# A change to a kernel

A Trainium2 kernel in raw Bass for eight cores. Each change is traced through the code before it is run; then its result is given, and at the end why.

## The inputs

From the reference program:

~~~python
kernel_name = 'mk_sandwich_d1_jaxref_2048_504ff4'
def setup_inputs(seed: int = 0):
    np.random.seed(seed)
    _w = jnp.asarray
    def _L0_attn_setup():
        import jax, jax.numpy as jnp
        import numpy as np
        NUM_HEADS = 16
        def _l2_normalize_complex(z):
            n = jnp.sqrt(jnp.sum(jnp.abs(z) ** 2, axis=-1, keepdims=True))
            return z / n
        key = jax.random.key(seed)
        k1, k2, k3, k4 = jax.random.split(key, 4)
        B, S, D = (4, 4096, 2048)
        scale = 1.0 / np.sqrt(D)
        return {'x': jax.random.normal(k1, (B, S, D), dtype=jnp.float32), 'W_q': jax.random.normal(k2, (D, D), dtype=jnp.float32) * scale, 'W_kv': jax.random.normal(k3, (D, D), dtype=jnp.float32) * scale, 'W_o': jax.random.normal(k4, (D, D), dtype=jnp.float32) * scale}
    _L0_attn_in = _L0_attn_setup()
    def _L0_ffn_setup():
        import jax, jax.numpy as jnp
        import numpy as np
        K = 2
        SCALING = 16.0 / 16.0
        key = jax.random.key(seed)
        ks = jax.random.split(key, 7)
        B, T, D, O, E, R = (2, 4096, 2048, 2048, 8, 16)
        return {'x': jax.random.normal(ks[0], (B, T, D), dtype=jnp.float32), 'W': jax.random.normal(ks[1], (O, D), dtype=jnp.float32) * (1.0 / np.sqrt(D)), 'b': jax.random.normal(ks[2], (O,), dtype=jnp.float32) * 0.02, 'lora_A': jax.random.normal(ks[3], (E, R, D), dtype=jnp.float32) * (1.0 / np.sqrt(D)), 'lora_B': jax.random.normal(ks[4], (E, O, R), dtype=jnp.float32) * 0.02, 'gate_w': jax.random.normal(ks[5], (E, D), dtype=jnp.float32) * 0.02, 'gate_b': jax.random.normal(ks[6], (E,), dtype=jnp.float32) * 0.02}
    _L0_ffn_in = _L0_ffn_setup()
    _d = {
        "L0_attn_x": _L0_attn_in["x"],
        "L0_attn_W_q": _L0_attn_in["W_q"],
        "L0_attn_W_kv": _L0_attn_in["W_kv"],
        "L0_attn_W_o": _L0_attn_in["W_o"],
        "L0_ffn_W": _L0_ffn_in["W"],
        "L0_ffn_b": _L0_ffn_in["b"],
        "L0_ffn_lora_A": _L0_ffn_in["lora_A"],
        "L0_ffn_lora_B": _L0_ffn_in["lora_B"],
        "L0_ffn_gate_w": _L0_ffn_in["gate_w"],
        "L0_ffn_gate_b": _L0_ffn_in["gate_b"],
    }
    _x0 = _d["L0_attn_x"]
    _d["L0_attn_x"] = jax.random.normal(jax.random.fold_in(jax.random.key(seed), 1), (8, 2048, 2048), dtype=_x0.dtype)
    del _x0
    return _d
~~~

## The kernel

This version passes the check below. Parts that the changes do not touch are left out, as marked.

~~~python
import numpy as np
import ml_dtypes
import concourse.bass as bass
import concourse.mybir as mybir
from concourse.bass_utils import run_bass_kernel_spmd
F32 = mybir.dt.float32
BF16 = mybir.dt.bfloat16
AF = mybir.ActivationFunctionType
ALU = mybir.AluOpType
D = 2048
S = 2048
NT = 16
HD = 128
NCH = 16
NSET = 16
EPS = 1e-5
NCORES = 8
BF = ml_dtypes.bfloat16
def _host_consts():
    j = np.arange(HD)
    f = np.arange(64)
    ang = 2.0 * np.pi * (np.outer(f, j) % HD) / HD
    alt = np.where(j % 2 == 0, 1.0, -1.0)
    fwd = np.zeros((HD, HD))
    fwd[:64] = np.cos(ang) / 8.0
    fwd[64:] = -np.sin(ang) / 8.0
    fwd[0] = (1.0 + alt) / 16.0
    fwd[64] = (1.0 - alt) / 16.0
    inv = np.zeros((HD, HD))
    inv[:, :64] = np.cos(ang).T / 128.0
    inv[:, 64:] = -np.sin(ang).T / 128.0
    inv[:, 0] = (1.0 + alt) / 256.0
    inv[:, 64] = (1.0 - alt) / 256.0
    bones = np.zeros((HD, HD))
    bones[:64, :64] = 1.0
    bones[64:, 64:] = 1.0
    sgn = -np.ones((HD, 1), dtype=np.float32)
    sgn[0] = 1.0
    sgn[64] = 1.0
    return dict(phit=np.ascontiguousarray(fwd.T).astype(BF), psi=inv.astype(BF),
                bones=bones.astype(BF), ident=np.eye(HD).astype(BF), sgn=sgn)
def slot_of(s, b):
    return 2 * b + s if s < 2 else 8 + 4 * (s - 2) + b
SLOTS = [(i % 2, i // 2) for i in range(8)] + [(s, b) for s in range(2, NSET) for b in range(4)]
LAST = len(SLOTS) - 1
NPART = [8, 8, 8, 4]
def fold_w_at(s, a):
    if s < 3:
        return 8 * s + 4 * a
    if s < 11:
        return 24 + 16 * (s - 3) + 4 * a
    return 152 + 8 * (s - 11) + 4 * a
def fold_o_at(h):
    return 24 + 16 * (h // 2) + 8 + 4 * (h % 2)
FIRST_FOLDS = [4, 5, 6, 7, 0, 1, 2, 3, 4, 5, 6, 7, 4, 5, 6, 7]
NFOLD = 192
def fold_bank(n):
    return FIRST_FOLDS[n] if n < 16 else 4 + n % 3
def fold_before(n):
    for m in range(n - 1, -1, -1):
        if fold_bank(m) == fold_bank(n):
            return m
    return None
def by_dve(n):
    return n < 24 and n % 2 == 1
def copied_act(n):
    return n // 2 + 1 if n < 24 else n - 11
def copied_dve(n):
    return (n + 1) // 2
def raw_slot_w(s, a):
    return 2 * s + a if s < 2 else a
def raw_count_w(s):
    return 1 if s < 2 else s
def ybank(t, nn):
    return 2 * ((2 * t + nn // 2) % 3) + nn % 2
def fbank(t, nn):
    return 2 * ((2 * (NT + t) + nn // 2) % 3) + nn % 2
def build_nc():
    nc = bass.Bass("TRN2", target_bir_lowering=False,
                   dynamic_dma_scratch_size=16384)
    xt_d = nc.dram_tensor("xt", [4, 128, 8192], F32, kind="ExternalInput")
    x_d = nc.dram_tensor("x", [S, D], F32, kind="ExternalInput")
    wq_d = nc.dram_tensor("wq", [D, D], F32, kind="ExternalInput")
    wkv_d = nc.dram_tensor("wkv", [D, D], F32, kind="ExternalInput")
    wot_d = nc.dram_tensor("wot", [D, D], F32, kind="ExternalInput")
    wt_d = nc.dram_tensor("wt", [D, D], F32, kind="ExternalInput")
    agw_d = nc.dram_tensor("agw", [128, NCH * 136], F32, kind="ExternalInput")
    bbt_d = nc.dram_tensor("bbt", [128, D], F32, kind="ExternalInput")
    bias_d = nc.dram_tensor("bias", [128, D], F32, kind="ExternalInput")
    gb_d = nc.dram_tensor("gb", [128, 8], F32, kind="ExternalInput")
    phit_d = nc.dram_tensor("phit", [HD, HD], BF16, kind="ExternalInput")
    psi_d = nc.dram_tensor("psi", [HD, HD], BF16, kind="ExternalInput")
    bones_d = nc.dram_tensor("bones", [HD, HD], BF16, kind="ExternalInput")
    ident_d = nc.dram_tensor("ident", [HD, HD], BF16, kind="ExternalInput")
    sgn_d = nc.dram_tensor("sgn", [HD, 1], F32, kind="ExternalInput")
    x1s_d = nc.dram_tensor("x1s", [S, D], BF16, kind="Internal")
    wos_d = nc.dram_tensor("wos", [128, 4 * 8192], BF16, kind="Internal")
    out_d = nc.dram_tensor("out", [S, D], F32, kind="ExternalOutput")
    XT = nc.alloc_sbuf_tensor("XT", [128, 32768], BF16)
    VH = nc.alloc_sbuf_tensor("VH", [128, 32768], BF16)
    WK = nc.alloc_sbuf_tensor("WK", [128, 39936], BF16)
    XTF = XT.bitcast(F32)
    WKF = WK.bitcast(F32)
    PHIT = nc.alloc_sbuf_tensor("PHIT", [HD, HD], BF16)
    PSI = nc.alloc_sbuf_tensor("PSI", [HD, HD], BF16)
    BONES = nc.alloc_sbuf_tensor("BONES", [HD, HD], BF16)
    IDENT = nc.alloc_sbuf_tensor("IDENT", [HD, HD], BF16)
    SM = nc.alloc_sbuf_tensor("SM", [128, 144], F32)
    RAW = [WK[:, i * 2048:(i + 1) * 2048] for i in range(4)]
    WF = [WK[:, 8192 + i * 4096:8192 + (i + 1) * 4096] for i in range(3)]
    KT = WK[:, 20480:24576]
    QT = WK[:, 24576:28672]
    KT2 = VH[:, 10 * 2048:12 * 2048]
    KC = WK[:, 28672:32768]
    SQ2 = [WK[:, 32768 + i * 1536:32768 + i * 1536 + 1024] for i in range(2)]
    SQS = [WK[:, 33792 + i * 1536:33792 + i * 1536 + 512] for i in range(2)]
    LNT = [WKF[:, 17920 + i * 512:17920 + (i + 1) * 512] for i in range(2)]
    INV = [WK[:, 37888 + i * 512:37888 + (i + 1) * 512] for i in range(2)]
    T1A = VH[:, 14 * 2048:16 * 2048]
    T1B = WK[:, 0:4096]
    STG = [VH[:, 12 * 2048:13 * 2048], VH[:, 13 * 2048:14 * 2048]]
    AGW = WK[:, 28672:30848]
    BBT = WK[:, 30848:32896]
    X = [WK[:, 32896:34944], WK[:, 34944:36992]]
    XN = WK[:, 36992:39040]
    XAS = [WK[:, 39040 + i * 128:39040 + (i + 1) * 128] for i in range(2)]
    XAST = [WK[:, 39296 + i * 128:39296 + (i + 1) * 128] for i in range(2)]
    BIAS = XTF[:, 2048:4096]
    X1R = [XT[:, 8192 + i * 2048:8192 + (i + 1) * 2048] for i in range(3)]
    Y = [XTF[:, 7168 + i * 2048:7168 + (i + 1) * 2048] for i in range(3)]
    def wchunk(c, lo, hi):
        base = WK if c < 14 else XT
        off = c * 2048 if c < 14 else (c - 14) * 2048
        return base[:, off + lo:off + hi]
    SGN = SM[:, 0:1]
    EPSC = SM[:, 1:2]
    ZERO = SM[:, 2:3]
    SUM = [SM[:, 3 + i:4 + i] for i in range(2)]
    NMEAN = [SM[:, 5 + i:6 + i] for i in range(2)]
    ST = SM[:, 8:32]
    MV = SM[:, 32:34]
    LV = SM[:, 34:35]
    RS = SM[:, 35:36]
    NMR = SM[:, 36:37]
# ... lines 145 to 148 left out
    GBB = SM[:, 72:80]
    LG = SM[:, 80:88]
    M8 = SM[:, 88:96]
    EX = SM[:, 96:104]
    W8 = SM[:, 104:112]
    NM1 = SM[:, 112:113]
    GS = SM[:, 113:114]
    GR = SM[:, 114:115]
    PS = nc.alloc_psum_tensor("PS", [128, 4096], F32)
    PSB = PS.bitcast(BF16)
    def bank(b, lo=0, hi=512):
        return PS[:, b * 512 + lo:b * 512 + hi]
    def spec(s):
        if s == 2:
            return KT2
        return KT if s % 2 == 0 else QT
    def spec_block(s, b):
        return spec(s).rearrange("p (r t) -> p r t", r=2)[:, :, b * 512:(b + 1) * 512]
    def sem(name):
        return nc.alloc_semaphore(name)
    d_phit, d_bones, d_sgn = sem("d_phit"), sem("d_bones"), sem("d_sgn")
    d_psi, d_ident, d_gb = sem("d_psi"), sem("d_ident"), sem("d_gb")
    d_raw = [sem("d_raw%d" % i) for i in range(4)]
    d_xt = [[sem("d_xt%d_%d" % (b, k)) for k in range(NPART[b])] for b in range(4)]
    d_stg = [[sem("d_stg%d%d" % (i, r)) for r in range(2)] for i in range(2)]
    d_wo = [sem("d_wo%d" % i) for i in range(4)]
    d_x = [sem("d_x%d" % i) for i in range(2)]
    d_w = [sem("d_w%d" % i) for i in range(16)]
    d_agw, d_bbt, d_bias = sem("d_agw"), sem("d_bbt"), sem("d_bias")
    d_x1s = [sem("d_x1s%d" % i) for i in range(2)]
    d_x1r = [sem("d_x1r%d" % i) for i in range(3)]
    d_out = [sem("d_out%d" % i) for i in range(3)]
    d_fin = [sem("d_fin%d" % i) for i in range(4)]
    folded = sem("pe_folded")
    projected = sem("pe_projected")
    normed = sem("pe_normed")
    multiplied = sem("pe_multiplied")
    headed = sem("pe_headed")
    turned = sem("pe_turned")
    transposed = sem("pe_transposed")
    fed = sem("pe_fed")
    summed = sem("act_summed")
    copied_a = sem("act_copied")
    evacuated = sem("act_evacuated")
    logged = sem("act_logged")
    inverted = sem("act_inverted")
    rstd_y = sem("act_rstd_y")
    rstd_x = sem("act_rstd_x")
    rstd_f = sem("act_rstd_f")
    exped = sem("act_exped")
    xnt_copied = sem("act_xnt_copied")
    turned_out = sem("act_turned_out")
    shifted = sem("act_shifted")
    eps_set = sem("dve_eps_set")
    centered = sem("dve_centered")
    copied_d = sem("dve_copied")
    squared = sem("dve_squared")
    scaled = sem("dve_scaled")
    scanned = sem("dve_scanned")
    qt_used = sem("dve_qt_used")
    vh_made = sem("dve_vh_made")
    var_y = sem("dve_var_y")
    x1_half = sem("dve_x1_half")
    var_x = sem("dve_var_x")
    xn_made = sem("dve_xn_made")
    maxed = sem("dve_maxed")
    gated = sem("dve_gated")
    added = sem("dve_added")
    var_f = sem("dve_var_f")
    nmr_made = sem("dve_nmr_made")
    finished = sem("dve_finished")
    def gpsimd_program(e):
        def load_w(s, a):
            i = raw_slot_w(s, a)
            if s == 2:
                e.wait_ge(folded, fold_w_at(0, a) + 4)
            elif s > 2:
                e.wait_ge(folded, fold_w_at(s - 1, a) + 4)
            src = wkv_d if s % 2 == 0 else wq_d
            h = 2 * (s // 2) + a
            e.dma_start(RAW[i], src.ap()[h * 128:(h + 1) * 128, :]).then_inc(d_raw[i], 16)
        def load_o(h):
            i = 2 + h % 2
            e.wait_ge(folded, fold_w_at(1, h) + 4 if h < 2 else fold_o_at(h - 2) + 4)
            e.dma_start(RAW[i], wot_d.ap()[h * 128:(h + 1) * 128, :]).then_inc(d_raw[i], 16)
        def load_xt(b):
            w = 8192 // NPART[b]
            for k in range(NPART[b]):
                e.dma_start(XT[:, b * 8192 + k * w:b * 8192 + (k + 1) * w],
                            xt_d.ap()[b, :, k * w:(k + 1) * w]).then_inc(d_xt[b][k], 16)
        for s in range(2):
            for a in range(2):
# ... lines 241 to 256 left out
        e.wait_ge(vh_made, 16)
        e.wait_ge(projected, LAST + 1)
        e.wait_ge(normed, LAST + 1)
        e.wait_ge(inverted, LAST + 1)
        for t in range(2):
            e.dma_start(X[t], x_d.ap()[t * 128:(t + 1) * 128, :]).then_inc(d_x[t], 16)
        for t in range(1, NT):
            if t < 15:
                e.dma_start(wchunk(t - 1, 0, 2048),
                            wt_d.ap()[(t - 1) * 128:t * 128, :]).then_inc(d_w[t - 1], 16)
            if t == 14:
                e.dma_start(AGW, agw_d.ap()).then_inc(d_agw, 16)
            if t == 15:
                e.dma_start(BBT, bbt_d.ap()).then_inc(d_bbt, 16)
                e.wait_ge(multiplied, 4 * 15 + 1)
                for c in (14, 15):
                    e.dma_start(wchunk(c, 0, 2048),
                                wt_d.ap()[c * 128:(c + 1) * 128, :]).then_inc(d_w[c], 16)
            if t + 1 < NT:
                u = t + 1
                e.wait_ge(d_x1s[u % 2], 16 * (u // 2))
                e.wait_ge(xn_made, u - 1)
                e.dma_start(X[u % 2], x_d.ap()[u * 128:(u + 1) * 128, :]).then_inc(d_x[u % 2], 16)
    def sync_program(e):
        e.dma_start(PHIT[:, :], phit_d.ap()).then_inc(d_phit, 16)
        e.dma_start(BONES[:, :], bones_d.ap()).then_inc(d_bones, 16)
        e.wait_ge(d_xt[0][NPART[0] - 1], 16)
        e.dma_start(SGN, sgn_d.ap()).then_inc(d_sgn, 16)
        e.dma_start(PSI[:, :], psi_d.ap()).then_inc(d_psi, 16)
        e.dma_start(IDENT[:, :], ident_d.ap()).then_inc(d_ident, 16)
        e.dma_start(GBB, gb_d.ap()).then_inc(d_gb, 16)
        for h in range(16):
            p, a = h // 2, h % 2
            e.wait_ge(copied_a, copied_act(fold_o_at(h) + 3))
            dst = wos_d.ap().rearrange("q (n c i) -> q n c i", n=4, c=16)
            src = STG[a].rearrange("q (n i) -> q n i", n=4)
            for r in range(2):
                e.dma_start(dst[a * 64:(a + 1) * 64, :, 2 * p + r, :],
                            src[r * 64:(r + 1) * 64]).then_inc(d_stg[a][r], 16)
        for a in range(2):
            for r in range(2):
                e.wait_ge(d_stg[a][r], 16 * 8)
        for nn in range(4):
            e.wait_ge(projected, slot_of(15, nn) + 1)
            e.dma_start(XT[:, nn * 8192:(nn + 1) * 8192],
                        wos_d.ap()[:, nn * 8192:(nn + 1) * 8192]).then_inc(d_wo[nn], 16)
        def load_x1(t):
            e.wait_ge(d_x1s[t % 2], 16 * (t // 2 + 1))
            if t >= 3:
                e.wait_ge(finished, t - 2)
            e.dma_start(X1R[t % 3], x1s_d.ap()[t * 128:(t + 1) * 128, :]).then_inc(d_x1r[t % 3], 16)
        for t in range(NT):
            if t == 15:
                e.wait_ge(multiplied, 4 * 15 + 1)
                e.dma_start(BIAS, bias_d.ap()).then_inc(d_bias, 16)
                e.wait_ge(multiplied, 4 * 15 + 2)
                for k in range(3):
                    load_x1(k)
            e.wait_ge(x1_half, 2 * t + 2)
            e.dma_start(x1s_d.ap()[t * 128:(t + 1) * 128, :], X[t % 2]).then_inc(d_x1s[t % 2], 16)
        for t in range(NT - 1):
            e.wait_ge(finished, t + 1)
            e.dma_start(out_d.ap()[t * 128:(t + 1) * 128, :], Y[t % 3]).then_inc(d_out[t % 3], 16)
            if t + 3 < NT:
                load_x1(t + 3)
        for ch in range(4):
            cs = slice(ch * 512, (ch + 1) * 512)
            e.wait_ge(finished, 16 + ch)
            e.dma_start(out_d.ap()[15 * 128:16 * 128, cs], Y[0][:, cs]).then_inc(d_fin[ch], 16)
        for k in range(3):
            e.wait_ge(d_out[k], 16 * 5)
        for ch in range(4):
            e.wait_ge(d_fin[ch], 16)
    def scalar_program(e):
        def sum_raw(s, a):
            i = raw_slot_w(s, a)
            e.wait_ge(d_raw[i], 16 * raw_count_w(s))
            k = 2 * s + a
            e.activation(RAW[i], RAW[i], AF.Identity, accum_out=SUM[k % 2]).then_inc(summed, 1)
        def copy_w(s, a, g):
            n = fold_w_at(s, a) + g
            e.wait_ge(folded, n + 1)
            if s >= 3 and g == 0:
                e.wait_ge(projected, slot_of(s - 3, 3) + 1)
            src = bank(fold_bank(n)).rearrange("p (c r f) -> p c r f", c=4, r=2)
            dst = WF[s % 3].rearrange("p (c r a f) -> p c r a f", c=16, r=2, a=2)[:, 4 * g:4 * g + 4, :, a, :]
            e.activation(dst, src, AF.Identity).then_inc(copied_a, 1)
        def copy_o(h, nn):
            n = fold_o_at(h) + nn
            e.wait_ge(folded, n + 1)
            if h >= 2 and nn == 0:
                for r in range(2):
                    e.wait_ge(d_stg[h % 2][r], 16 * (h // 2))
            e.activation(STG[h % 2][:, nn * 512:(nn + 1) * 512], bank(fold_bank(n)),
                         AF.Identity).then_inc(copied_a, 1)
        def evacuate(i):
            s, b = SLOTS[i]
            bk = 2 * (i % 2)
            e.wait_ge(projected, i + 1)
            if b == 0 and s >= 4 and s % 2 == 0:
                e.wait_ge(scanned, s // 2)
            if b == 0 and s >= 3 and s % 2 == 1:
                e.wait_ge(qt_used, s // 2)
            e.activation(spec_block(s, b), PS[:, bk * 512:(bk + 2) * 512].rearrange("p (r t) -> p r t", r=2),
                         AF.Identity).then_inc(evacuated, 1)
        def invert(i):
            e.wait_ge(normed, i + 1)
            e.activation(LNT[i % 2], bank(7), AF.Ln).then_inc(logged, 1)
            e.drain()
            if i >= 2:
                e.wait_ge(scaled, i - 1)
            e.activation(INV[i % 2], LNT[i % 2], AF.Exp, scale=-0.5).then_inc(inverted, 1)
# ... lines 369 to 398 left out
        for i, (s, b) in enumerate(SLOTS):
# ... lines 400 to 403 left out
            if b >= 2 and s <= 9:
# ... lines 405 to 411 left out
                copy_o(h, 3)
            elif fold and i == 8:
                copy_w(s + 1, b, 0)
                sum_raw(s + 1, 1)
# ... lines 416 to 418 left out
                copy_w(s + 1, b, 3)
            elif fold:
                copy_w(s + 1, b, 0)
                copy_w(s + 1, b, 1)
# ... lines 423 to 426 left out
                copy_w(s + 1, b, 3)
            else:
                if b == 3 and s + 2 < NSET:
                    sum_raw(s + 2, 0)
                invert(i - 1)
        evacuate(LAST)
        invert(LAST)
        def copy_xnt(t):
            for half in range(2):
                e.wait_ge(transposed, 2 * t + half + 1)
                dst = VH.rearrange("p (c n) -> p c n", c=16)[:, 8 * half:8 * half + 8, t * 128:(t + 1) * 128]
                src = PSB[:, (6 + half) * 1024:(7 + half) * 1024].rearrange("p (c n) -> p c n", c=8)
                e.activation(dst, src, AF.Identity).then_inc(xnt_copied, 1)
        for t in range(NT):
            e.wait_ge(var_y, t + 1)
            e.activation(LV, MV[:, 1:2], AF.Ln, bias=EPSC)
            e.drain()
            e.activation(RS, LV, AF.Exp, scale=-0.5).then_inc(rstd_y, 1)
            e.wait_ge(var_x, t + 1)
            e.activation(LV3, MV3[:, 1:2], AF.Ln, bias=EPSC)
            e.drain()
            e.activation(RS3, LV3, AF.Exp, scale=-0.5).then_inc(rstd_x, 1)
            if t < 15:
                copy_xnt(t)
        def gate(t):
            e.wait_ge(maxed, t + 1)
            e.activation(EX, LG, AF.Exp, bias=NM1).then_inc(exped, 1)
        def turn(t):
            e.wait_ge(turned, t + 1)
            if t >= 2:
                e.wait_ge(fed, 4 * (t - 2) + 4)
            e.activation(XAST[t % 2], PSB[:, 7 * 1024:7 * 1024 + 128], AF.Identity).then_inc(turned_out, 1)
        def rstd(t):
            e.wait_ge(var_f, t + 1)
            e.activation(LV, MV[:, 1:2], AF.Ln, bias=EPSC)
            e.drain()
            e.activation(RS, LV, AF.Exp, scale=-0.5).then_inc(rstd_f, 1)
        gate(0)
        turn(0)
        copy_xnt(15)
        for t in range(NT):
            if t + 1 < NT:
                gate(t + 1)
                turn(t + 1)
            rstd(t)
        e.wait_ge(nmr_made, 1)
        e.wait_ge(d_x1r[0], 16 * 6)
        for ch in range(1, 4):
            cs = slice(ch * 512, (ch + 1) * 512)
            e.activation(X1R[0][:, cs], X1R[0][:, cs], AF.Identity, bias=NMR).then_inc(shifted, 1)
    def vector_program(e):
        def center(s, a):
            i = raw_slot_w(s, a)
            k = 2 * s + a
            e.wait_ge(summed, k + 1)
            e.tensor_scalar_mul(NMEAN[k % 2], SUM[k % 2], -1.0 / D)
            e.drain()
            e.tensor_scalar(RAW[i], RAW[i], NMEAN[k % 2], None, ALU.add).then_inc(centered, 1)
        def copy_w(s, a, g):
            n = fold_w_at(s, a) + g
            e.wait_ge(folded, n + 1)
            src = bank(fold_bank(n)).rearrange("p (c r f) -> p c r f", c=4, r=2)
            dst = WF[s % 3].rearrange("p (c r a f) -> p c r a f", c=16, r=2, a=2)[:, 4 * g:4 * g + 4, :, a, :]
            e.tensor_copy(dst, src).then_inc(copied_d, 1)
        def square(i):
            s, b = SLOTS[i]
            src = spec_block(s, b)
            sq = SQ2[i % 2]
            e.wait_ge(evacuated, i + 1)
            if i >= 2:
                e.wait_ge(normed, i - 1)
            e.tensor_mul(sq.rearrange("p (r t) -> p r t", r=2), src, src)
            e.drain()
            e.tensor_add(SQS[i % 2], sq[:, 0:512], sq[:, 512:1024]).then_inc(squared, 1)
        def normalize(i):
            t = spec_block(*SLOTS[i])
            inv = INV[i % 2][:, None, :].broadcast_to([128, 2, 512])
            e.wait_ge(inverted, i + 1)
            e.tensor_mul(t, t, inv).then_inc(scaled, 1)
            e.drain()
        def scan(p, r):
            part = slice(r * 2048, (r + 1) * 2048)
            op = e.tensor_tensor_scan(KC[:, part], spec(2 * p)[:, part], ZERO.broadcast_to([128, 2048]),
                                      0.0, ALU.add, ALU.add)
            if r == 1:
                op.then_inc(scanned, 1)
                e.drain()
        def product_re(p):
# ... lines 515 to 525 left out
            e.drain()
            e.tensor_add(VH[:, 2 * p * 2048:(2 * p + 1) * 2048], lo, hi).then_inc(vh_made, 1)
            e.drain()
        def product_im(p):
            t1 = T1A if p < 7 else T1B
            lo, hi = t1[:, 0:2048], t1[:, 2048:4096]
            e.tensor_mul(lo, QT[:, 0:2048], KC[:, 2048:4096])
            e.tensor_mul(hi, QT[:, 2048:4096], KC[:, 0:2048]).then_inc(qt_used, 1)
            e.drain()
            e.tensor_add(VH[:, (2 * p + 1) * 2048:(2 * p + 2) * 2048], lo, hi).then_inc(vh_made, 1)
            e.drain()
        e.memset(ZERO, 0.0)
# ... lines 538 to 565 left out
        for i, (s, b) in enumerate(SLOTS):
# ... lines 567 to 586 left out
            elif b == 1:
                product_re(s // 2 - 1)
            elif b == 2:
                product_im(s // 2 - 1)
        square(LAST)
        normalize(LAST - 1)
        normalize(LAST)
        product_re(7)
        product_im(7)
        for t in range(NT):
            x = X[t % 2]
            for nn in range(4):
                e.wait_ge(multiplied, 4 * t + nn + 1)
                e.bn_stats(ST[:, 6 * nn:6 * nn + 6], bank(ybank(t, nn)))
            e.drain()
            e.bn_aggr(MV, ST).then_inc(var_y, 1)
            e.wait_ge(rstd_y, t + 1)
            e.scalar_tensor_tensor(NMR, MV[:, 0:1], -1.0, RS, ALU.mult, ALU.mult)
            e.drain()
            e.wait_ge(d_x[t % 2], 16 * (t // 2 + 1))
            e.tensor_scalar(x, x, NMR, None, ALU.add)
            e.drain()
            for half in range(2):
                b0 = ybank(t, 2 * half)
                hs = slice(half * 1024, (half + 1) * 1024)
                e.scalar_tensor_tensor(x[:, hs], PS[:, b0 * 512:(b0 + 2) * 512], RS, x[:, hs],
                                       ALU.mult, ALU.add).then_inc(x1_half, 1)
            e.drain()
            for ch in range(4):
                e.bn_stats(ST3[:, 6 * ch:6 * ch + 6], x[:, ch * 512:(ch + 1) * 512])
            e.drain()
            e.bn_aggr(MV3, ST3).then_inc(var_x, 1)
            e.wait_ge(rstd_x, t + 1)
            if t >= 1:
                e.wait_ge(transposed, 2 * t)
            e.tensor_scalar(XN, x, MV3[:, 0:1], RS3, ALU.subtract, ALU.mult).then_inc(xn_made, 1)
        def gate(t):
            e.wait_ge(headed, t + 1)
            if t == 0:
                e.wait_ge(d_gb, 16)
            e.tensor_add(LG, bank(6, 128, 136), GBB)
            e.drain()
            e.max(M8, LG)
            e.drain()
            e.tensor_scalar_mul(NM1, M8[:, 0:1], -1.0).then_inc(maxed, 1)
            e.wait_ge(exped, t + 1)
            e.scalar_tensor_tensor(W8, LG, M8[:, 1:2], EX, ALU.is_ge, ALU.mult, accum_out=GS)
            e.drain()
            e.reciprocal(GR, GS)
            e.drain()
            if t >= 2:
                e.wait_ge(turned, t - 1)
            e.scalar_tensor_tensor(XAS[t % 2].rearrange("p (a b) -> p a b", a=8),
                                   bank(6, 0, 128).rearrange("p (a b) -> p a b", a=8), GR,
                                   W8[:, :, None].broadcast_to([128, 8, 16]), ALU.mult,
                                   ALU.mult).then_inc(gated, 1)
        def add_bias(t, half):
            b0 = fbank(t, 2 * half)
            y = Y[t % 3][:, half * 1024:(half + 1) * 1024]
            e.wait_ge(fed, 4 * t + 2 * half + 2)
            if t == 0:
                e.wait_ge(d_bias, 16)
            if t >= 3:
                e.wait_ge(d_out[t % 3], 16 * (t // 3))
            e.tensor_add(y, PS[:, b0 * 512:(b0 + 2) * 512],
                         BIAS[:, half * 1024:(half + 1) * 1024]).then_inc(added, 1)
            e.drain()
            for k in range(2):
                ch = 2 * half + k
                e.bn_stats(ST[:, 6 * ch:6 * ch + 6], y[:, k * 512:(k + 1) * 512])
        def finish(t):
            y, x1 = Y[t % 3], X1R[t % 3]
            e.drain()
            e.bn_aggr(MV, ST).then_inc(var_f, 1)
            e.wait_ge(rstd_f, t + 1)
            e.scalar_tensor_tensor(NMR, MV[:, 0:1], -1.0, RS, ALU.mult, ALU.mult)
            e.drain()
            e.wait_ge(d_x1r[t % 3], 16 * (t // 3 + 1))
            e.tensor_scalar(x1, x1, NMR, None, ALU.add)
            e.drain()
            e.scalar_tensor_tensor(y, y, RS, x1, ALU.mult, ALU.add).then_inc(finished, 1)
# ... lines 668 to 675 left out
        for ch in (2, 3):
            cs = slice(ch * 512, (ch + 1) * 512)
            e.wait_ge(fed, 4 * 15 + ch + 1)
            e.tensor_add(y[:, cs], bank(fbank(15, ch)), BIAS[:, cs])
            e.drain()
# ... lines 681 to 694 left out
    def tensor_program(e):
        def free_fold_bank(n):
            m = fold_before(n)
            if m is None:
                return
            if by_dve(m):
                e.wait_ge(copied_d, copied_dve(m))
            else:
                e.wait_ge(copied_a, copied_act(m))
        def fold_w(s, a, g):
            n = fold_w_at(s, a) + g
            i = raw_slot_w(s, a)
            b = fold_bank(n)
            if g == 0:
                e.wait_ge(centered, 2 * s + a + 1)
            free_fold_bank(n)
            for k in range(4):
                c = 4 * g + k
                op = e.matmul(bank(b, k * 128, (k + 1) * 128), RAW[i][:, c * 128:(c + 1) * 128],
                              PHIT[:, :], start=True, stop=True)
            op.then_inc(folded, 1)
        def fold_o(h, nn):
            n = fold_o_at(h) + nn
            i = 2 + h % 2
            if nn == 0:
                e.wait_ge(d_raw[i], 16 * (2 + h // 2))
            if h == 0 and nn == 0:
                e.wait_ge(d_psi, 16)
            free_fold_bank(n)
            e.matmul(bank(fold_bank(n)), PSI[:, :], RAW[i][:, nn * 512:(nn + 1) * 512],
                     start=True, stop=True).then_inc(folded, 1)
        def spin(b, count):
            for _ in range(count):
                e.matmul(bank(b, 0, 128), PHIT[:, :], PHIT[:, :], start=True, stop=True)
        def project(i, r, c):
            s, b = SLOTS[i]
            op = e.matmul(bank(2 * (i % 2) + r), WF[s % 3][:, c * 256 + r * 128:c * 256 + (r + 1) * 128],
                          XT[:, b * 8192 + c * 512:b * 8192 + (c + 1) * 512],
                          start=(c == 0), stop=(c == NCH - 1))
            if (r, c) == (1, NCH - 1):
                op.then_inc(projected, 1)
        def begin_slot(i):
            s, b = SLOTS[i]
            if b == 0:
                n = fold_w_at(s, 1) + 3
                if by_dve(n):
                    e.wait_ge(copied_a, copied_act(n - 1))
                    e.wait_ge(copied_d, copied_dve(n))
                else:
                    e.wait_ge(copied_a, copied_act(n))
            if i >= 2:
                e.wait_ge(evacuated, i - 1)
        def part(i, k):
            b = SLOTS[i][1]
            m = NCH // NPART[b]
            if k == 0:
                begin_slot(i)
            if i % 2 == 0:
                e.wait_ge(d_xt[b][k], 16)
            for c in range(k * m, (k + 1) * m):
                for r in range(2):
                    project(i, r, c)
        def norm(i):
            e.wait_ge(squared, i + 1)
            if i == 0:
                e.wait_ge(d_bones, 16)
                e.wait_ge(copied_d, copied_dve(15))
            else:
                e.wait_ge(logged, i)
            e.matmul(bank(7), BONES[:, :], SQS[i % 2], start=True, stop=True).then_inc(normed, 1)
        e.wait_ge(d_phit, 16)
        spin(0, 128)
# ... lines 767 to 799 left out
        for i, (s, b) in enumerate(SLOTS):
# ... lines 801 to 803 left out
            fold = b < 2 and s + 1 < NSET
            first, step = (14, 5) if i == 8 else (4, 8)
            for r in range(2):
                for c in range(NCH):
                    project(i, r, c)
                    done = r * NCH + c + 1
                    g = (done - first) // step
                    at_fold = done == first + step * g and 0 <= g < 4
# ... lines 812 to 817 left out
        def multiply(t, nn, chunks):
            bk = ybank(t, nn)
            for c in chunks:
                op = e.matmul(bank(bk), VH[:, c * 2048 + t * 128:c * 2048 + (t + 1) * 128],
                              XT[:, nn * 8192 + c * 512:nn * 8192 + (c + 1) * 512],
                              start=(c == 0), stop=(c == NCH - 1))
            if c == NCH - 1:
                op.then_inc(multiplied, 1)
        def transpose_xn(t):
            e.wait_ge(xn_made, t + 1)
            for half in range(2):
                if t == 15 and half == 0:
                    e.wait_ge(gated, 1)
                elif t == 15:
                    e.wait_ge(turned_out, 1)
                elif t >= 1:
                    e.wait_ge(xnt_copied, 2 * t - 1 + half)
                for k in range(8):
                    c = 8 * half + k
                    op = e.transpose(PSB[:, (6 + half) * 1024 + k * 128:(6 + half) * 1024 + (k + 1) * 128],
                                     XN[:, c * 128:(c + 1) * 128], IDENT[:, :])
                op.then_inc(transposed, 1)
        e.wait_ge(evacuated, LAST)
        e.wait_ge(d_wo[0], 16)
        e.wait_ge(vh_made, 14)
        multiply(0, 0, range(14))
        norm(LAST)
        e.wait_ge(d_wo[1], 16)
        multiply(0, 1, range(14))
        e.wait_ge(evacuated, LAST + 1)
        e.wait_ge(d_wo[2], 16)
        multiply(0, 2, range(14))
# ... lines 850 to 856 left out
        multiply(0, 0, [15])
        for nn in range(1, 4):
            multiply(0, nn, [14, 15])
        for t in range(1, NT):
            for nn in range(4):
                u = 2 * t + nn // 2
                if u >= 3 and nn % 2 == 0:
                    e.wait_ge(x1_half, u - 2)
                if t == 1 and nn == 0:
                    multiply(1, 0, [14, 15])
                else:
                    multiply(t, nn, range(NCH))
            if t == 1:
                e.wait_ge(d_ident, 16)
                e.wait_ge(logged, LAST + 1)
            transpose_xn(t - 1)
        def head(t):
            if t == 0:
                e.wait_ge(d_agw, 16)
                e.wait_ge(xnt_copied, 2 * 15)
            elif t == 1:
                e.wait_ge(xnt_copied, 2 * 16)
            else:
                e.wait_ge(gated, t)
            for c in range(NCH):
                op = e.matmul(bank(6, 0, 136), VH[:, c * 2048 + t * 128:c * 2048 + (t + 1) * 128],
                              AGW[:, c * 136:(c + 1) * 136], start=(c == 0), stop=(c == NCH - 1))
            op.then_inc(headed, 1)
        def turn(t):
            e.wait_ge(gated, t + 1)
            if t >= 2:
                e.wait_ge(turned_out, t)
            e.transpose(PSB[:, 7 * 1024:7 * 1024 + 128], XAS[t % 2], IDENT[:, :]).then_inc(turned, 1)
        def feed(t, nn):
            u = 2 * t + nn // 2
            if nn % 2 == 0:
                if u < 3:
                    e.wait_ge(x1_half, 30 + u)
                else:
                    e.wait_ge(added, u - 2)
            for c in range(NCH):
                if t == 0 and nn == 0:
                    e.wait_ge(d_w[c], 16)
                e.matmul(bank(fbank(t, nn)), VH[:, c * 2048 + t * 128:c * 2048 + (t + 1) * 128],
                         wchunk(c, nn * 512, (nn + 1) * 512), start=(c == 0), stop=False)
        def feed_low(t, nn):
            if nn == 0:
                e.wait_ge(turned_out, t + 1)
            if t == 0 and nn == 0:
                e.wait_ge(d_bbt, 16)
            e.matmul(bank(fbank(t, nn)), XAST[t % 2], BBT[:, nn * 512:(nn + 1) * 512],
                     start=False, stop=True).then_inc(fed, 1)
        e.wait_ge(xnt_copied, 2)
        feed(0, 0)
        feed(0, 1)
        head(0)
        feed(0, 2)
        turn(0)
        feed(0, 3)
        transpose_xn(15)
        feed(1, 0)
        for nn in range(4):
            feed_low(0, nn)
        head(1)
        feed(1, 1)
        turn(1)
# ... lines 923 to 925 left out
        for nn in (2, 3):
            feed(1, nn)
            feed_low(1, nn)
        turn(2)
        for t in range(2, NT):
            for nn in range(4):
                feed(t, nn)
                feed_low(t, nn)
                if nn == 1 and t + 1 < NT:
                    head(t + 1)
            if t + 1 < NT:
                turn(t + 1)
    with nc.Block("main") as blk:
        @blk.sync
        def _(e):
            sync_program(e)
        @blk.gpsimd
        def _(e):
            gpsimd_program(e)
        @blk.scalar
        def _(e):
            scalar_program(e)
        @blk.vector
        def _(e):
            vector_program(e)
        @blk.tensor
        def _(e):
            tensor_program(e)
    return nc
_cached = {}
def _get_nc():
    if "nc" not in _cached:
        _cached["nc"] = build_nc()
    return _cached["nc"]
def make_in_maps(inputs):
    cs = _host_consts()
    W_q = np.asarray(inputs["L0_attn_W_q"], dtype=np.float32)
    W_kv = np.asarray(inputs["L0_attn_W_kv"], dtype=np.float32)
    W_o = np.asarray(inputs["L0_attn_W_o"], dtype=np.float32)
    W = np.asarray(inputs["L0_ffn_W"], dtype=np.float32)
    b = np.asarray(inputs["L0_ffn_b"], dtype=np.float32)
    lA = np.asarray(inputs["L0_ffn_lora_A"], dtype=np.float32)
    lB = np.asarray(inputs["L0_ffn_lora_B"], dtype=np.float32)
    gw = np.asarray(inputs["L0_ffn_gate_w"], dtype=np.float32)
    gb = np.asarray(inputs["L0_ffn_gate_b"], dtype=np.float32)
    x = np.asarray(inputs["L0_attn_x"], dtype=np.float32)
    wot = np.ascontiguousarray(W_o.T)
    wt = np.ascontiguousarray(W.T)
    A_allT = lA.reshape(128, D).T
    comb = np.concatenate([A_allT.reshape(NCH, 128, 128),
                           gw.T.reshape(NCH, 128, 8)], axis=2)
    agw = np.ascontiguousarray(comb.transpose(1, 0, 2)).reshape(128, NCH * 136)
    bbt = np.ascontiguousarray(lB.transpose(0, 2, 1)).reshape(128, D)
    bias = np.ascontiguousarray(np.broadcast_to(b[None, :], (128, D)))
    gbb = np.ascontiguousarray(np.broadcast_to(gb[None, :], (128, 8)))
    shared = dict(wq=np.ascontiguousarray(W_q), wkv=np.ascontiguousarray(W_kv),
                  wot=wot, wt=wt, agw=agw, bbt=bbt, bias=bias, gb=gbb, **cs)
    in_maps = []
    for core in range(NCORES):
        m = dict(shared)
        m["x"] = np.ascontiguousarray(x[core])
        m["xt"] = np.ascontiguousarray(
            x[core].reshape(4, 512, NCH, 128).transpose(0, 3, 2, 1)).reshape(4, 128, 8192)
        in_maps.append(m)
    return in_maps
def kernel(**inputs):
    nc = _get_nc()
    in_maps = make_in_maps(inputs)
    res = run_bass_kernel_spmd(nc, in_maps, core_ids=list(range(NCORES)))
    out = np.stack([np.asarray(r["out"], dtype=np.float32)
                    for r in res.results], axis=0)
    return out
~~~

## The check

Each version is built for the chip and then run in the instruction-level simulator with its race detector on. The run must end, and the outputs must be finite and agree with the reference within bounds. A version can fail by a data race, a semaphore race, a deadlock, NaN or inf, wrong values, a read of memory that it has not written, or a refusal by the build. The simulator fills memory that was never written with NaN and refuses most reads of bytes that still belong to an earlier tile.

## Change 1, to the kernel above

~~~diff
--- before.py
+++ after.py
@@ -72,9 +72,9 @@
 def raw_count_w(s):
     return 1 if s < 2 else s
 def ybank(t, nn):
+    return 2 * ((2 * t + nn // 2) % 4) + nn % 2
+def fbank(t, nn):
     return 2 * ((2 * t + nn // 2) % 3) + nn % 2
-def fbank(t, nn):
-    return 2 * ((2 * (NT + t) + nn // 2) % 3) + nn % 2
 def build_nc():
     nc = bass.Bass("TRN2", target_bir_lowering=False,
                    dynamic_dma_scratch_size=16384)
@@ -94,6 +94,7 @@
     ident_d = nc.dram_tensor("ident", [HD, HD], BF16, kind="ExternalInput")
     sgn_d = nc.dram_tensor("sgn", [HD, 1], F32, kind="ExternalInput")
     x1s_d = nc.dram_tensor("x1s", [S, D], BF16, kind="Internal")
+    xns_d = nc.dram_tensor("xns", [NT, 128, D], BF16, kind="Internal")
     wos_d = nc.dram_tensor("wos", [128, 4 * 8192], BF16, kind="Internal")
     out_d = nc.dram_tensor("out", [S, D], F32, kind="ExternalOutput")
     XT = nc.alloc_sbuf_tensor("XT", [128, 32768], BF16)
@@ -123,11 +124,22 @@
     BBT = WK[:, 30848:32896]
     X = [WK[:, 32896:34944], WK[:, 34944:36992]]
     XN = WK[:, 36992:39040]
+    XB = [WK[:, 28672:30720], WK[:, 30848:32896]]
     XAS = [WK[:, 39040 + i * 128:39040 + (i + 1) * 128] for i in range(2)]
     XAST = [WK[:, 39296 + i * 128:39296 + (i + 1) * 128] for i in range(2)]
     BIAS = XTF[:, 2048:4096]
     X1R = [XT[:, 8192 + i * 2048:8192 + (i + 1) * 2048] for i in range(3)]
     Y = [XTF[:, 7168 + i * 2048:7168 + (i + 1) * 2048] for i in range(3)]
+    def xb_index(t):
+        return t - 13 if t >= 14 else t % 2
+    def xb_uses(t):
+        return 0 if t == 15 else 7 if t == 14 else t // 2
+    def xblocks(t):
+        return (XB + [X[0]])[xb_index(t)]
+    def xn_rows(t):
+        return X1R[2] if t == 0 else VH[:, t * 2048:(t + 1) * 2048]
+    def xn(t, c):
+        return xn_rows(t).rearrange("p (n c) -> p c n", c=NCH)[:, c, :]
     def wchunk(c, lo, hi):
         base = WK if c < 14 else XT
         off = c * 2048 if c < 14 else (c - 14) * 2048
@@ -177,6 +189,8 @@
     d_agw, d_bbt, d_bias = sem("d_agw"), sem("d_bbt"), sem("d_bias")
     d_x1s = [sem("d_x1s%d" % i) for i in range(2)]
     d_x1r = [sem("d_x1r%d" % i) for i in range(3)]
+    d_xns = [sem("d_xns%d" % i) for i in range(3)]
+    d_xn = [sem("d_xn%d" % i) for i in range(NT)]
     d_out = [sem("d_out%d" % i) for i in range(3)]
     d_fin = [sem("d_fin%d" % i) for i in range(4)]
     folded = sem("pe_folded")
@@ -185,7 +199,6 @@
     multiplied = sem("pe_multiplied")
     headed = sem("pe_headed")
     turned = sem("pe_turned")
-    transposed = sem("pe_transposed")
     fed = sem("pe_fed")
     summed = sem("act_summed")
     copied_a = sem("act_copied")
@@ -196,7 +209,6 @@
     rstd_x = sem("act_rstd_x")
     rstd_f = sem("act_rstd_f")
     exped = sem("act_exped")
-    xnt_copied = sem("act_xnt_copied")
     turned_out = sem("act_turned_out")
     shifted = sem("act_shifted")
     eps_set = sem("dve_eps_set")
@@ -211,6 +223,7 @@
     x1_half = sem("dve_x1_half")
     var_x = sem("dve_var_x")
     xn_made = sem("dve_xn_made")
+    turned_x = sem("dve_turned_x")
     maxed = sem("dve_maxed")
     gated = sem("dve_gated")
     added = sem("dve_added")
@@ -265,13 +278,15 @@
                 e.dma_start(wchunk(t - 1, 0, 2048),
                             wt_d.ap()[(t - 1) * 128:t * 128, :]).then_inc(d_w[t - 1], 16)
             if t == 14:
+                e.wait_ge(d_xns[0], 64 * 7)
                 e.dma_start(AGW, agw_d.ap()).then_inc(d_agw, 16)
             if t == 15:
-                e.dma_start(BBT, bbt_d.ap()).then_inc(d_bbt, 16)
                 e.wait_ge(multiplied, 4 * 15 + 1)
                 for c in (14, 15):
                     e.dma_start(wchunk(c, 0, 2048),
                                 wt_d.ap()[c * 128:(c + 1) * 128, :]).then_inc(d_w[c], 16)
+                e.wait_ge(d_xns[1], 64 * 8)
+                e.dma_start(BBT, bbt_d.ap()).then_inc(d_bbt, 16)
             if t + 1 < NT:
                 u = t + 1
                 e.wait_ge(d_x1s[u % 2], 16 * (u // 2))
@@ -300,6 +315,13 @@
             e.wait_ge(projected, slot_of(15, nn) + 1)
             e.dma_start(XT[:, nn * 8192:(nn + 1) * 8192],
                         wos_d.ap()[:, nn * 8192:(nn + 1) * 8192]).then_inc(d_wo[nn], 16)
+        def store_xn(t):
+            e.wait_ge(turned_x, t + 1)
+            for a in range(4):
+                e.dma_start(xns_d.ap()[t].rearrange("(q i) (a n) -> a i q n", q=4, a=4)[a],
+                            xblocks(t).rearrange("p (q n) -> p q n", q=4)[32 * a:32 * a + 32]).then_inc(d_xns[xb_index(t)], 16)
+        def load_xn(t):
+            e.dma_start(xn_rows(t), xns_d.ap()[t]).then_inc(d_xn[t], 16)
         def load_x1(t):
             e.wait_ge(d_x1s[t % 2], 16 * (t // 2 + 1))
             if t >= 3:
@@ -310,10 +332,19 @@
                 e.wait_ge(multiplied, 4 * 15 + 1)
                 e.dma_start(BIAS, bias_d.ap()).then_inc(d_bias, 16)
                 e.wait_ge(multiplied, 4 * 15 + 2)
-                for k in range(3):
+                load_xn(0)
+                for k in range(2):
                     load_x1(k)
             e.wait_ge(x1_half, 2 * t + 2)
             e.dma_start(x1s_d.ap()[t * 128:(t + 1) * 128, :], X[t % 2]).then_inc(d_x1s[t % 2], 16)
+            store_xn(t)
+        e.wait_ge(multiplied, 64)
+        for t in range(1, NT):
+            if t == 3:
+                e.wait_ge(fed, 4)
+                load_x1(2)
+            e.wait_ge(d_xns[xb_index(t)], 64 * (xb_uses(t) + 1))
+            load_xn(t)
         for t in range(NT - 1):
             e.wait_ge(finished, t + 1)
             e.dma_start(out_d.ap()[t * 128:(t + 1) * 128, :], Y[t % 3]).then_inc(d_out[t % 3], 16)
@@ -431,12 +462,6 @@
                 invert(i - 1)
         evacuate(LAST)
         invert(LAST)
-        def copy_xnt(t):
-            for half in range(2):
-                e.wait_ge(transposed, 2 * t + half + 1)
-                dst = VH.rearrange("p (c n) -> p c n", c=16)[:, 8 * half:8 * half + 8, t * 128:(t + 1) * 128]
-                src = PSB[:, (6 + half) * 1024:(7 + half) * 1024].rearrange("p (c n) -> p c n", c=8)
-                e.activation(dst, src, AF.Identity).then_inc(xnt_copied, 1)
         for t in range(NT):
             e.wait_ge(var_y, t + 1)
             e.activation(LV, MV[:, 1:2], AF.Ln, bias=EPSC)
@@ -446,8 +471,6 @@
             e.activation(LV3, MV3[:, 1:2], AF.Ln, bias=EPSC)
             e.drain()
             e.activation(RS3, LV3, AF.Exp, scale=-0.5).then_inc(rstd_x, 1)
-            if t < 15:
-                copy_xnt(t)
         def gate(t):
             e.wait_ge(maxed, t + 1)
             e.activation(EX, LG, AF.Exp, bias=NM1).then_inc(exped, 1)
@@ -463,7 +486,6 @@
             e.activation(RS, LV, AF.Exp, scale=-0.5).then_inc(rstd_f, 1)
         gate(0)
         turn(0)
-        copy_xnt(15)
         for t in range(NT):
             if t + 1 < NT:
                 gate(t + 1)
@@ -617,9 +639,13 @@
             e.drain()
             e.bn_aggr(MV3, ST3).then_inc(var_x, 1)
             e.wait_ge(rstd_x, t + 1)
-            if t >= 1:
-                e.wait_ge(transposed, 2 * t)
             e.tensor_scalar(XN, x, MV3[:, 0:1], RS3, ALU.subtract, ALU.mult).then_inc(xn_made, 1)
+            if t == 15:
+                e.wait_ge(d_x1s[0], 16 * 8)
+            elif t >= 2:
+                e.wait_ge(d_xns[xb_index(t)], 64 * xb_uses(t))
+            e.drain()
+            e.transpose(xblocks(t).rearrange("p (q j c) -> p q c j", q=4, c=NCH), XN).then_inc(turned_x, 1)
         def gate(t):
             e.wait_ge(headed, t + 1)
             if t == 0:
@@ -823,20 +849,6 @@
                               start=(c == 0), stop=(c == NCH - 1))
             if c == NCH - 1:
                 op.then_inc(multiplied, 1)
-        def transpose_xn(t):
-            e.wait_ge(xn_made, t + 1)
-            for half in range(2):
-                if t == 15 and half == 0:
-                    e.wait_ge(gated, 1)
-                elif t == 15:
-                    e.wait_ge(turned_out, 1)
-                elif t >= 1:
-                    e.wait_ge(xnt_copied, 2 * t - 1 + half)
-                for k in range(8):
-                    c = 8 * half + k
-                    op = e.transpose(PSB[:, (6 + half) * 1024 + k * 128:(6 + half) * 1024 + (k + 1) * 128],
-                                     XN[:, c * 128:(c + 1) * 128], IDENT[:, :])
-                op.then_inc(transposed, 1)
         e.wait_ge(evacuated, LAST)
         e.wait_ge(d_wo[0], 16)
         e.wait_ge(vh_made, 14)
@@ -860,30 +872,29 @@
         for t in range(1, NT):
             for nn in range(4):
                 u = 2 * t + nn // 2
-                if u >= 3 and nn % 2 == 0:
-                    e.wait_ge(x1_half, u - 2)
+                if u >= 4 and nn % 2 == 0:
+                    e.wait_ge(x1_half, u - 3)
                 if t == 1 and nn == 0:
                     multiply(1, 0, [14, 15])
                 else:
                     multiply(t, nn, range(NCH))
-            if t == 1:
-                e.wait_ge(d_ident, 16)
-                e.wait_ge(logged, LAST + 1)
-            transpose_xn(t - 1)
+                if t == 1 and nn == 1:
+                    e.wait_ge(logged, LAST + 1)
         def head(t):
             if t == 0:
                 e.wait_ge(d_agw, 16)
-                e.wait_ge(xnt_copied, 2 * 15)
-            elif t == 1:
-                e.wait_ge(xnt_copied, 2 * 16)
+                e.wait_ge(x1_half, 32)
             else:
                 e.wait_ge(gated, t)
+            e.wait_ge(d_xn[t], 16)
             for c in range(NCH):
-                op = e.matmul(bank(6, 0, 136), VH[:, c * 2048 + t * 128:c * 2048 + (t + 1) * 128],
+                op = e.matmul(bank(6, 0, 136), xn(t, c),
                               AGW[:, c * 136:(c + 1) * 136], start=(c == 0), stop=(c == NCH - 1))
             op.then_inc(headed, 1)
         def turn(t):
             e.wait_ge(gated, t + 1)
+            if t == 0:
+                e.wait_ge(d_ident, 16)
             if t >= 2:
                 e.wait_ge(turned_out, t)
             e.transpose(PSB[:, 7 * 1024:7 * 1024 + 128], XAS[t % 2], IDENT[:, :]).then_inc(turned, 1)
@@ -891,13 +902,13 @@
             u = 2 * t + nn // 2
             if nn % 2 == 0:
                 if u < 3:
-                    e.wait_ge(x1_half, 30 + u)
+                    e.wait_ge(x1_half, 29 + u)
                 else:
                     e.wait_ge(added, u - 2)
             for c in range(NCH):
                 if t == 0 and nn == 0:
                     e.wait_ge(d_w[c], 16)
-                e.matmul(bank(fbank(t, nn)), VH[:, c * 2048 + t * 128:c * 2048 + (t + 1) * 128],
+                e.matmul(bank(fbank(t, nn)), xn(t, c),
                          wchunk(c, nn * 512, (nn + 1) * 512), start=(c == 0), stop=False)
         def feed_low(t, nn):
             if nn == 0:
@@ -906,14 +917,13 @@
                 e.wait_ge(d_bbt, 16)
             e.matmul(bank(fbank(t, nn)), XAST[t % 2], BBT[:, nn * 512:(nn + 1) * 512],
                      start=False, stop=True).then_inc(fed, 1)
-        e.wait_ge(xnt_copied, 2)
+        e.wait_ge(d_xn[0], 16)
         feed(0, 0)
         feed(0, 1)
         head(0)
         feed(0, 2)
         turn(0)
         feed(0, 3)
-        transpose_xn(15)
         feed(1, 0)
         for nn in range(4):
             feed_low(0, nn)
@@ -957,6 +967,8 @@
     if "nc" not in _cached:
         _cached["nc"] = build_nc()
     return _cached["nc"]
+def by_blocks(w):
+    return w.reshape(4, 16, 32, -1).transpose(1, 0, 2, 3).reshape(D, -1)
 def make_in_maps(inputs):
     cs = _host_consts()
     W_q = np.asarray(inputs["L0_attn_W_q"], dtype=np.float32)
@@ -970,10 +982,10 @@
     gb = np.asarray(inputs["L0_ffn_gate_b"], dtype=np.float32)
     x = np.asarray(inputs["L0_attn_x"], dtype=np.float32)
     wot = np.ascontiguousarray(W_o.T)
-    wt = np.ascontiguousarray(W.T)
+    wt = np.ascontiguousarray(by_blocks(W.T))
     A_allT = lA.reshape(128, D).T
-    comb = np.concatenate([A_allT.reshape(NCH, 128, 128),
-                           gw.T.reshape(NCH, 128, 8)], axis=2)
+    comb = np.concatenate([by_blocks(A_allT).reshape(NCH, 128, 128),
+                           by_blocks(gw.T).reshape(NCH, 128, 8)], axis=2)
     agw = np.ascontiguousarray(comb.transpose(1, 0, 2)).reshape(128, NCH * 136)
     bbt = np.ascontiguousarray(lB.transpose(0, 2, 1)).reshape(128, D)
     bias = np.ascontiguousarray(np.broadcast_to(b[None, :], (128, D)))
~~~

### Trace

1. The hunks in order:
 - `ybank` goes to modulo 4 (all 8 banks) and `fbank` to u % 3.
 - New DRAM tensor `xns_d`.
 - `XB` lies over AGW and BBT. Helpers `xb_index`, `xb_uses`, `xblocks`, `xn_rows` and `xn` are new.
 - Semaphores `d_xns[3]`, `d_xn[16]` and `turned_x` come in; `transposed` and `xnt_copied` go.
 - gpsimd: waits before the AGW load, and BBT moves behind a wait.
 - sync: `store_xn`, `load_xn`, and `load_x1(2)` later.
 - ACT: `copy_xnt` removed.
 - DVE: 32×32 transpose of XN added.
 - PE: `transpose_xn` removed, bank waits changed, `head` and `feed` read `xn(t, c)`.
 - Host: `by_blocks` permutes wt, A and gate rows.

2. Is the layout consistent? The DVE transpose works in 32×32 blocks. Block k = 16q + c of XN gives XB[32a+i, 512q + 16j + c] = XN[32a+j, 512q + 32c + i]. `store_xn` puts row 32a+i, part q at xns row 32q+i, columns 512a + n. `xn(t, c)` takes column 16·token + c with token = 32a+j, which is 512a + 16j + c. So partition 32q+i of chunk c holds feature 512q + 32c + i. `by_blocks` puts w[q, c, i] at row 128c + 32q + i, the same feature. Values agree, for the gate and LoRA columns too. The operands are bf16 SBUF to SBUF on VectorE, the path that the Trainium skill's VectorE page gives as 32×32 blocks only. Whether the builder takes a 4-D output with a 2-D input is not printed.

3. Slots of XB. t = 0, 2, .., 12 use index 0 (7 uses), t = 1, 3, .., 13 and 14 use index 1 (8 uses), t = 15 uses X[0]. Each use adds 4·16 = 64. DVE waits `d_xns[xb_index(t)]` for `64 * xb_uses(t)`: t = 2 waits 64, t = 13 waits 384, t = 14 waits 448. The previous stores are therefore complete before overwriting and before the next stores on that semaphore. For t = 15, `d_x1s[0]` at 128 covers the store of X[0] from t = 14. No later x load goes to X[0], because u = 15 uses X[1].

4. AGW and BBT. AGW is 28672:30848; gpsimd waits 64·7 on `d_xns[0]`, all uses of XB[0]. BBT is 30848:32896; it waits 64·8 on `d_xns[1]`. AGW ends at 30848, where XB[1] begins, so neither load reaches a live buffer. On first use these bytes held KC and the head of SQ2[0], whose printed readers and writers are on VectorE. Some of `product_re` is left out.

5. Do y banks collide with old users? u = 3 takes banks 6 and 7. The line `e.wait_ge(logged, LAST + 1)` comes after t = 1, nn = 1, so ACT has read the norm result in bank 7. u = 4 reuses u = 0 and waits x1_half 1; u = 31 waits 28, releasing u = 27, its bank predecessor. For feed, u = 0 sits in banks 0 and 1, last used by y step 28, released at x1_half 29; steps 1 and 2 wait 30 and 31. `head(0)` waits 32 for bank 6, and `turn` follows it. All these counts hold.

6. Does the loss of the waits in `transpose_xn` open XN? XN is now written and read only by DVE. A drain stands between the tensor_scalar and the transpose, and the next trip's drains precede the next write.

7. Does sync stall for ever? At t = 15 it waits multiplied 61 and 62, which need x1_half 28 at most, from t = 13. After the loop it waits multiplied 64, loads xn 1 and 2, then waits fed 4. That needs feed(0, ·), head(0), turn(0), feed(1, 0) and BBT. BBT needs store_xn(14), issued earlier. No cycle shows.

8. `load_xn(0)` has no direct `d_xns` wait. Vector t = 2 waited 64, and `store_xn(2)` waits turned_x 3 on sync, so the store of t = 0 is known complete. Its target X1R[2] is XT 12288:14336, in the nn = 1 block, free after multiplied 62. `load_x1(2)` overwrites it after fed 4, behind head(0) and feed(0, 3); matmuls complete in order on the TensorE queue.

9. Who orders `load_xn(t)` for t ≥ 1 against its readers? The target is VH[:, 2048t:2048(t+1)]. Its write waits multiplied 64, so old reads of VH are closed. New reads come from `head(t)` and `feed(t, nn)`. `head` has `e.wait_ge(d_xn[t], 16)`. `feed` waits only x1_half or added, and d_w at t = 0. So each feed leans on an earlier wait in the PE stream.

10. That stream by hand: `e.wait_ge(d_xn[0], 16)`, feed(0, 0), feed(0, 1), head(0) with d_xn[0], feed(0, 2), turn(0) with gated 1 and d_ident, feed(0, 3), then `feed(1, 0)`. For t = 1, nn = 0, u = 2 and its only wait is x1_half 31. It reads `xn(1, c)` from VH[:, 2048:4096]. The first wait on d_xn[1] is in `head(1)`, after feed(1, 0) and the four feed_low(0, nn).

11. Could another path carry d_xn[1]? In the printed lines only `head` and the start of the feed section wait on any d_xn; the name is new, so lines left out and unchanged cannot hold it. gated 1 comes from headed 1 and exped, neither of which depends on load_xn(1). x1_half 31 comes from vector t = 15, while load_xn(1) is issued after multiplied 64. BBT and d_w are not downstream of it either. Thus the DMA write of VH[:, 2048:4096] and feed(1, 0)'s reads have no order. In time, four feeds of 16 matmuls and a gate stand ahead of feed(1, 0), so the data would usually have landed; that is timing, not a semaphore.

12. Remaining readers: feed(1, 1) follows head(1). For t ≥ 3, head(t) comes in trip t − 1. For t = 2, `feed(2, 0)` needs head(2), which may be among the left-out lines 923 to 925. `load_x1(k)` keeps its own d_x1r waits.

13. Weighing: values, slots, banks and liveness close. The DVE operand shape is a small unknown at build. The unordered pair load_xn(1) against feed(1, 0) exists on every schedule by semaphores, so a race report on VH is forecast as the first failure.

Verdict before the run: it fails with a data race (chance of passing: 7 in 100).

### Result

The version failed with a data race.

~~~text
RaceCondition: Single-core race (core 0)
READ(VH) without proper synchronization with prior op WRITE(VH) that updates d_xn1 to 16, but this READ only waited on d_xn1 >= 0. The prior op is SDMA packets on HWDGE queue of SP (qSPDynamicHW) engines 0,1,2,3,4,5,6,7,8,9,10,11,12,13,14,15 (#126 on engine 0).
Prior Instruction I-234 :  SP DMACopy out=[dt.bfloat16@VH_set+2048:[[32768, 128], [1, 2048]]] in=[dt.bfloat16@xns_set+262144:[[2048, 128], [1, 2048]]] queue=qSPDynamicHW mode=Copy oob_is_err=True cce_op=AluOpType.bypass single_packet=False ant_dge_precooked=True  update:S[d_xn1]+=16
Current Instruction I-8097 :  PE Matmult out=[dt.float32@PS_set+2048:[[4096, 128], [1, 512]]] in=[dt.bfloat16@WK_set:[[39936, 128], [1, 512]], dt.bfloat16@VH_set+2048:[[32768, 128], [16, 128]]] start_tensor_calc=True stop_tensor_calc=False tile_size=(128, 128) tile_position=(0, 0) 
~~~

## Trying a fix

Step 11 found this fault. I-234 is load_xn(1), the write of VH from 2048 that raises d_xn1 to 16. I-8097 reads xn(1, 0) into PS+2048, bank 4, which is fbank(1, 0). It is feed(1, 0), ahead of head(1), so a d_xn[1] wait belongs before it.

~~~diff
--- before.py
+++ after.py
@@ -925,4 +925,5 @@
         turn(0)
         feed(0, 3)
+        e.wait_ge(d_xn[1], 16)
         feed(1, 0)
         for nn in range(4):
~~~

The wait orders all reads of row block 1 after its load. load_xn(1) is issued after multiplied 64 and before sync's wait for fed 4, so no cycle arises. Later feeds follow their own heads: turn(2) needs gated 3, hence head(2), before feed(2, 0). Remaining risks are a fault further on that the race hid, above all in the reuse of X1R[2], and a wrong value in the permuted layout; both close by hand. Chance of passing: 88 in 100.

The patched version passed the check.

The run confirms that the one wait before `feed(1, 0)` closes the reported race and shows no second fault that the check can see; the patched version was not run on a chip. The patch cures the fault and keeps the whole change. It gives up only a start of `feed(1, 0)` before its rows have landed. A wait on `d_xn[t]` at `nn == 0` in `feed` would be another place.

## Why change 1 failed

The Trainium skill's DMA page makes the completion semaphore the only ordering with a DMA, so PE's first read of a slice must come after a wait for that slice's own semaphore, or for that of a later load on the same queue and the same engines, made by PE or by an engine on which PE has since waited. In the passing kernel `head(0)`'s `e.wait_ge(xnt_copied, 2 * 15)`, which covers t = 0 to 14, stood ahead of `feed(1, 0)`.

On a chip a late load would feed stale VH; how often is not run.

The trace in hindsight. The forecast was right, and for the reported cause; steps 9 to 11 decided it, down to the pair.

Step 8 holds, also where it says that the store of t = 0 is known complete: `turned_x` 3 follows DVE's wait for 64 on `d_xns[0]`, and sync issues `load_xn(0)` at the top of its trip t = 15, after `store_xn(14)`, having passed `turned_x` 15. The order is therefore real, through DVE, and the patched version passed with no direct `d_xns[0]` wait there. Step 7's bound is loose: `multiplied` 61 and 62 need `x1_half` 27, the wait of u = 30; 28 is the wait of u = 31.

Step 12's doubt about `feed(2, 0)` can be closed from printed lines: `turn(2)` stands before it and waits `gated` 3, which needs `headed` 3 and so `head(2)` with its wait on `d_xn[2]`. The passing run settles that the builder accepts the DVE transpose's shapes.

To carry over. When an on-chip copy that filled a matmul operand is replaced by one DMA per slice, walk the consumer engine's stream and find, before the first read of each slice and not only of slice 0, that slice's completion wait, made there or by another engine on which the stream has since waited.
